# A change to a kernel

A Trainium2 kernel in Tile for eight cores. Each change is traced through the code before it is run; then its result is given, and at the end why.

## The inputs

From the reference program:

~~~python
kernel_name = 'mk_seq_postln_d1_jaxref_r4_5ff5ba'
~~~

The reference program's inputs, by name, type and shape, before any split over the cores:

~~~text
L0_attn_x: bfloat16 [4, 1024, 512]
L0_attn_wq: bfloat16 [512, 512]
L0_attn_bq: bfloat16 [512]
L0_attn_wk: bfloat16 [512, 512]
L0_attn_bk: bfloat16 [512]
L0_attn_wv: bfloat16 [512, 512]
L0_attn_bv: bfloat16 [512]
L0_attn_wo: bfloat16 [512, 512]
L0_attn_bo: bfloat16 [512]
L0_ffn_gate_w: bfloat16 [8, 512]
L0_ffn_w_gate: bfloat16 [8, 256, 512]
L0_ffn_w_up: bfloat16 [8, 256, 512]
L0_ffn_w_down: bfloat16 [8, 512, 256]
L0_ffn_sh_gate: bfloat16 [512, 512]
L0_ffn_sh_up: bfloat16 [512, 512]
L0_ffn_sh_down: bfloat16 [512, 512]
L0_ffn_se_gate_w: bfloat16 [1, 512]
~~~

## The kernel

This version passes the check below.

~~~python
import struct
import concourse.bass as bass
import concourse.tile as tile
from concourse import mybir
from concourse.kernels.custom_comms.mesh import tile_mesh_allgather_device, tile_mesh_alltoall_device
BF = mybir.dt.bfloat16
F32 = mybir.dt.float32
ACT = mybir.ActivationFunctionType
OP = mybir.AluOpType
AX = mybir.AxisListType
S_C = 3.2
SHIFT0 = 10.0
SAFE_LO, SAFE_HI = 1e-30, 1e30
MINUS1X2 = struct.unpack("<f", b"\x80\xbf\x80\xbf")[0]
def input_shard_spec():
    return {
        "L0_attn_x": (("core_a", "core_b"), None, None),
        "L0_attn_wq": ("hbm", None),
        "L0_attn_wk": ("hbm", None),
        "L0_attn_wv": ("hbm", None),
        "L0_attn_bq": ("hbm",),
    }
def kernel(tc, ins, outs):
    nc = tc.nc
    out = outs[0]
    x = ins["L0_attn_x"][0]
    pid = nc.partition_id()
    half = pid % 2
    peer = pid // 2 * 2 + (1 - half)
    with (
        tc.sbuf_pool(name="w", bufs=1) as wp,
        tc.sbuf_pool(name="a", bufs=1) as ap_,
        tc.sbuf_pool(name="wk", bufs=2) as wk,
        tc.psum_pool(name="ps", bufs=2) as psS,
        tc.psum_pool(name="pm", bufs=2) as psM,
        tc.psum_pool(name="pv", bufs=1) as psV,
    ):
        with tc.block(name="main", schedule_with_timeline_sim=True):
            def mm():
                return psM.tile([128, 512], F32, name="mm", tag="mm")
            def loadT(name, src2d, k, rows):
                t = wp.tile([128, k, rows], BF, name=name)
                nc.sync.dma_start_transpose(out=t[:], in_=src2d)
                return t
            xT = ap_.tile([128, 4, 1024], BF, name="xT")
            x_own = x[bass.ds(half * 512, 512), :]
            x_oth = x[bass.ds((1 - half) * 512, 512), :]
            wqT = loadT("wqT", ins["L0_attn_wq"][:, :], 4, 256)
            nc.sync.dma_start_transpose(out=xT[:, :, 0:512], in_=x_oth)
            wkT = loadT("wkT", ins["L0_attn_wk"][:, :], 4, 256)
            nc.sync.dma_start_transpose(out=xT[:, :, 512:1024], in_=x_own)
            wvT = loadT("wvT", ins["L0_attn_wv"][:, :], 4, 256)
            woT = wp.tile([128, 4, 512], BF, name="woT")
            wo = ins["L0_attn_wo"]
            nc.sync.dma_start_transpose(out=woT[:, 0:2, :], in_=wo[:, bass.ds(half * 256, 256)])
            nc.sync.dma_start_transpose(out=woT[:, 2:4, :], in_=wo[:, bass.ds((1 - half) * 256, 256)])
            shgT = loadT("shgT", ins["L0_ffn_sh_gate"][:, :], 4, 512)
            shuT = loadT("shuT", ins["L0_ffn_sh_up"][:, :], 4, 512)
            shdT = loadT("shdT", ins["L0_ffn_sh_down"][:, :], 4, 512)
            wgT = loadT("wgT", ins["L0_ffn_w_gate"][:, :, :].flatten_outer_dims(), 4, 2048)
            wuT = loadT("wuT", ins["L0_ffn_w_up"][:, :, :].flatten_outer_dims(), 4, 2048)
            wdT = loadT("wdT", ins["L0_ffn_w_down"][:, :, :].flatten_outer_dims(), 2, 4096)
            bqT = wp.tile([128, 2], BF, name="bqT")
            bvT = wp.tile([128, 4], BF, name="bvT")
            bv = ins["L0_attn_bv"]
            with nc.allow_non_contiguous_dma(reason="bias vectors"):
                nc.gpsimd.dma_start(out=bqT[:], in_=ins["L0_attn_bq"][:].rearrange("(j p) -> p j", p=128))
                for i, h0 in ((0, half), (2, 1 - half)):
                    nc.gpsimd.dma_start(out=bvT[:, i:i + 2],
                                        in_=bv[bass.ds(h0 * 256, 256)].rearrange("(j p) -> p j", p=128))
            bo = wp.tile([1, 512], BF, name="bo")
            nc.gpsimd.dma_start(out=bo[:], in_=ins["L0_attn_bo"][:].rearrange("(o c) -> o c", o=1))
            g9 = wp.tile([9, 512], BF, name="g9")
            nc.gpsimd.dma_start(out=g9[0:8, :], in_=ins["L0_ffn_gate_w"][:, :])
            nc.gpsimd.dma_start(out=g9[8:9, :], in_=ins["L0_ffn_se_gate_w"][:, :])
            xres = ap_.tile([128, 4, 512], BF, name="xres")
            nc.sync.dma_start(out=xres[:], in_=x_own.rearrange("(j p) c -> p j c", p=128))
            wz = wp.tile([128, 512], BF, name="wz")
            nc.vector.memset(wz[:], 0.0)
            pw = mm()
            for _ in range(16):
                nc.tensor.matmul(pw[:], lhsT=wz[:, 0:128], rhs=wz[:], start=True, stop=True)
            QA = ap_.tile([128, 2, 1024], BF, name="QA")
            QB = ap_.tile([128, 2, 1024], BF, name="QB")
            KA = ap_.tile([128, 2, 1024], BF, name="KA")
            KB = ap_.tile([128, 2, 1024], BF, name="KB")
            V = ap_.tile([128, 8, 8, 33], BF, name="V")
            warm = wp.tile([128, 1], F32, name="warm")
            nc.vector.memset(warm[:], 0.0)
            nc.scalar.activation(out=warm[:], in_=warm[:], func=ACT.Exp)
            mhalf = wp.tile([128, 1], F32, name="mhalf")
            nc.vector.memset(mhalf[:], -0.5)
            E = wp.tile([128, 128], BF, name="E")
            nc.vector.memset(E[:], 0.0)
            for src, dst in ((0, 32), (64, 96), (32, 0), (96, 64)):
                nc.vector.memset(E[src:src + 32, dst:dst + 1], S_C * S_C / 256.0)
            nc.vector.memset(V[:, :, :, 32:33], 1.0)
            for j0, j1 in ((0, 1), (1, 2)):
                for t, eng in ((KA, nc.vector), (KB, nc.gpsimd)):
                    for r in (32, 96):
                        eng.memset(t[r:r + 1, j0:j1, :].bitcast(F32), MINUS1X2)
            onesq = wp.tile([128, 128], BF, name="onesq")
            nc.vector.memset(onesq[:], 1.0)
            ones1 = wp.tile([1, 128], BF, name="ones1")
            nc.vector.memset(ones1[:], 1.0)
            identf = wp.tile([128, 128], F32, name="identf")
            ident = wp.tile([128, 128], BF, name="ident")
            nc.gpsimd.memset(identf[:], 0.0)
            nc.gpsimd.affine_select(out=identf[:], in_=identf[:], compare_op=OP.not_equal,
                                    fill=1.0, base=0, pattern=[[-1, 128]], channel_multiplier=1)
            nc.vector.tensor_copy(ident[:], identf[:])
            RS = 1.0 / 32.0 ** 0.5
            bqs = wp.tile([128, 2], F32, name="bqs")
            nc.vector.tensor_scalar(out=bqs[:], in0=bqT[:], scalar1=RS, scalar2=None, op0=OP.mult)
            ksum = ap_.tile([128, 4, 2], F32, name="ksum")
            kneg = ap_.tile([128, 4], F32, name="kneg")
            kss = ap_.tile([128, 4], F32, name="kss")
            Ejs, qsqs = {}, {}
            def k_proj(j):
                kr = wk.tile([128, 1024], BF, name="kraw")
                for hh in range(2):
                    p = mm()
                    for c in range(4):
                        nc.tensor.matmul(p[:], lhsT=wkT[:, c, j * 128:(j + 1) * 128],
                                         rhs=xT[:, c, hh * 512:(hh + 1) * 512],
                                         start=(c == 0), stop=(c == 3))
                    nc.scalar.activation(out=kr[:, hh * 512:(hh + 1) * 512], in_=p[:], func=ACT.Identity,
                                         accum_out=ksum[:, j, hh:hh + 1])
                nc.vector.tensor_scalar(out=kneg[:, j:j + 1], in0=ksum[:, j, 0:1], scalar1=ksum[:, j, 1:2],
                                        scalar2=-1.0 / 1024, op0=OP.add, op1=OP.mult)
                sqj = wk.tile([128, 256], BF, name="sqj")
                nc.scalar.activation(out=sqj[:], in_=kr[:, 0:256], func=ACT.Square,
                                     bias=kneg[:, j:j + 1], accum_out=kss[:, j:j + 1])
                Ej = wk.tile([128, 128], BF, name="Ej")
                nc.vector.tensor_scalar(out=Ej[:], in0=E[:], scalar1=kss[:, j:j + 1], scalar2=None, op0=OP.mult)
                for eng, dst, do, so in ((nc.vector, KA, 0, 0), (nc.vector, KA, 64, 64),
                                         (nc.vector, KB, 0, 32), (nc.vector, KB, 64, 96)):
                    eng.tensor_scalar(out=dst[do:do + 32, j, :], in0=kr[so:so + 32, :],
                                      scalar1=kneg[so:so + 32, j:j + 1], scalar2=None, op0=OP.add)
                Ejs[j] = Ej
            def k_shift(j, hh):
                p2 = mm()
                nc.tensor.matmul(p2[:], lhsT=Ejs[j][:], rhs=qsqs.pop((j, hh))[:], start=True, stop=True)
                sh = wk.tile([128, 512], F32, name="sh")
                nc.vector.tensor_scalar(out=sh[:].bitcast(mybir.dt.int32), in0=p2[:].bitcast(mybir.dt.int32),
                                        scalar1=0.5, scalar2=float(0x1FBD1DF5), op0=OP.mult, op1=OP.add)
                for dst, do, so in ((QA, 32, 32), (QA, 96, 96), (QB, 32, 0), (QB, 96, 64)):
                    nc.vector.tensor_scalar(out=dst[do:do + 1, j, hh * 512:(hh + 1) * 512], in0=sh[so:so + 1, :], scalar1=SHIFT0,
                                            scalar2=None, op0=OP.add)
            def q_proj(j, hh):
                p = mm()
                cols = slice(hh * 512, (hh + 1) * 512)
                for c in range(4):
                    nc.tensor.matmul(p[:], lhsT=wqT[:, c, j * 128:(j + 1) * 128], rhs=xT[:, c, cols],
                                     start=(c == 0), stop=(c == 3))
                qr = wk.tile([128, 512], BF, name="qraw", bufs=4)
                nc.scalar.activation(out=qr[:], in_=p[:], func=ACT.Identity, bias=bqs[:, j:j + 1], scale=RS)
                qsq = wk.tile([128, 512], BF, name="qsq", bufs=4)
                nc.vector.tensor_tensor(out=qsq[:], in0=qr[:], in1=qr[:], op=OP.mult)
                qsqs[j, hh] = qsq
                for dst, do, so in ((QA, 0, 0), (QA, 64, 64), (QB, 0, 32), (QB, 64, 96)):
                    nc.gpsimd.tensor_copy(dst[do:do + 32, j, cols], qr[so:so + 32, :])
            def v_proj(i, eng):
                p = mm()
                for k in range(2):
                    kt = 2 * i + k
                    for c in range(4):
                        nc.tensor.matmul(p[:, k * 256:(k + 1) * 256], lhsT=xT[:, c, kt * 128:(kt + 1) * 128],
                                         rhs=wvT[:, c, :], start=(c == 0 and k == 0), stop=(c == 3),
                                         skip_group_check=True)
                src_ = p[:].rearrange("p (k h d) -> p k h d", d=32, k=2)
                if eng == "act":
                    nc.scalar.copy(V[:, 2 * i:2 * i + 2, :, 0:32], src_)
                else:
                    nc.vector.tensor_copy(V[:, 2 * i:2 * i + 2, :, 0:32], src_)
            xresb = xres
            gT = wp.tile([128, 4, 9], BF, name="gT")
            def late_setup():
                p = mm()
                for c in range(4):
                    nc.tensor.matmul(p[:], lhsT=bvT[:, c:c + 1].to_broadcast([128, 128]), rhs=woT[:, c, :],
                                     start=(c == 0), stop=False)
                nc.tensor.matmul(p[:], lhsT=ones1[:], rhs=bo[:], start=False, stop=True)
                bob = ap_.tile([128, 512], F32, name="bob")
                nc.vector.tensor_copy(bob[:], p[:])
                for j in range(4):
                    nc.gpsimd.tensor_tensor(out=xresb[:, j, :], in0=xres[:, j, :], in1=bob[:], op=OP.add)
                pg = psM.tile([128, 4, 16], BF, name="pg", tag="mm")
                for c in range(4):
                    nc.tensor.transpose(pg[:, c, 0:9], g9[:, c * 128:(c + 1) * 128], ident[0:9, 0:9])
                nc.vector.tensor_copy(gT[:], pg[:, :, 0:9])
            of = out[:, :, :].flatten_outer_dims().rearrange("(r q p) c -> p q r c", q=4, p=128)
            ctxs = {}
            pending = []
            pvs = {}
            rcs = ap_.tile([128, 8, 8], F32, name="rcs")
            snd = [ap_.tile([128, 8, 256], BF, name="snd%d" % i) for i in range(2)]
            rcv = [ap_.tile([128, 8, 256], BF, name="rcv%d" % i) for i in range(2)]
            for t in snd:
                nc.gpsimd.memset(t[:].bitcast(F32), 0.0)
            for i, t in enumerate((woT, shgT, shuT, shdT, wgT, wuT, wdT)):
                nc.gpsimd.tensor_copy(rcv[0][:, 0, i:i + 1], t[:, 1, 0:1])
            def a_qk(pt, j, ab):
                QX, KX = ((QA, KA), (QB, KB))[ab]
                q0 = (pt % 2) * 512 + (pt // 2) * 128
                Ps = []
                for kh in range(2):
                    s = psS.tile([128, 2, 4, 128], F32, name="s", tag="s")
                    for k4 in range(4):
                        kt = kh * 4 + k4
                        for hd in range(2):
                            nc.tensor.matmul(
                                s[:, hd, k4, :],
                                lhsT=KX[64 * hd:64 * hd + 33, j, kt * 128:(kt + 1) * 128],
                                rhs=QX[64 * hd:64 * hd + 33, j, q0:q0 + 128],
                                start=True, stop=True)
                    P = wk.tile([128, 2, 4, 128], BF, name="P", bufs=6)
                    nc.scalar.activation(out=P[:], in_=s[:], func=ACT.Exp)
                    Ps.append(P)
                pending.append((pt, j, ab, Ps))
            def a_pv():
                pt, j, ab, Ps = pending.pop(0)
                if j == 0 and ab == 0:
                    pvs[0] = psV.tile([128, 8, 33], F32, name="pvacc", tag="pvacc")
                pv = pvs[0]
                for kh in range(2):
                    for hd in range(2):
                        head = 4 * j + ab + 2 * hd
                        for k4 in range(4):
                            kt = kh * 4 + k4
                            nc.tensor.matmul(pv[:, head, :], lhsT=Ps[kh][:, hd, k4, :],
                                             rhs=V[:, kt, head, :],
                                             start=(j == 0 and ab == 0 and kh == 0 and hd == 0 and k4 == 0),
                                             stop=(kt == 7), skip_group_check=True)
                if j == 1 and ab == 1:
                    c = pt // 2
                    rc = rcs[:, pt, :]
                    nc.vector.reciprocal(rc, pv[:, :, 32])
                    if pt % 2 == 0:
                        dst = snd[c % 2][:, bass.ds(peer, 1), :].rearrange("p o (h d) -> p (o h) d", d=32)
                    else:
                        ctxs[c] = wk.tile([128, 512], BF, name="ctx", bufs=3)
                        dst = ctxs[c][:, 0:256].rearrange("p (h d) -> p h d", d=32)
                    nc.vector.tensor_tensor(out=dst, in0=pv[:, :, 0:32],
                                            in1=rc.unsqueeze(2).to_broadcast([128, 8, 32]), op=OP.mult)
                    if pt % 2 == 0:
                        tile_mesh_alltoall_device(tc, rcv[c % 2][:], snd[c % 2][:],
                                                  replica_groups=[list(range(8))])
            def layernorm(dst, src, parts=1):
                st = wk.tile([128, nc.vector.BN_STATS_DIM], F32, name="st")
                nc.vector.bn_stats(out=st[:], in_=src)
                mv = wk.tile([128, nc.vector.BN_AGGR_DIM], F32, name="mv")
                nc.vector.bn_aggr(out=mv[:], in_=st[:])
                rs = wk.tile([128, 1], F32, name="rs")
                nc.vector.tensor_scalar(out=rs[:], in0=mv[:, 1:2], scalar1=1e-5, scalar2=None, op0=OP.add)
                nc.gpsimd.tensor_tensor(out=rs[:], in0=rs[:], in1=mhalf[:], op=OP.pow)
                w = 512 // parts
                for i in range(parts):
                    nc.vector.tensor_scalar(out=dst[:, i * w:(i + 1) * w], in0=src[:, i * w:(i + 1) * w],
                                            scalar1=mv[:, 0:1], scalar2=rs[:],
                                            op0=OP.subtract, op1=OP.mult)
            def transpose4(src):
                pt = psM.tile([128, 4, 128], BF, name="pt", tag="mm")
                for c in range(4):
                    nc.tensor.transpose(pt[:, c, :], src[:, c * 128:(c + 1) * 128], ident[:])
                t = wk.tile([128, 4, 128], BF, name="tT", bufs=4)
                nc.vector.tensor_copy(t[:], pt[:])
                return t
            def ffn_head(q, st):
                ctx = ctxs.pop(q)
                nc.vector.tensor_copy(ctx[:, 256:512].unsqueeze(1), rcv[q % 2][:, bass.ds(peer, 1), :])
                cT = transpose4(ctx[:])
                yield
                po = mm()
                for c in range(4):
                    nc.tensor.matmul(po[:], lhsT=cT[:, c, :], rhs=woT[:, c, :], start=(c == 0), stop=(c == 3))
                x1 = wk.tile([128, 512], F32, name="x1")
                nc.vector.tensor_tensor(out=x1[:], in0=po[:], in1=xresb[:, q, :], op=OP.add)
                x2 = wk.tile([128, 512], BF, name="x2")
                layernorm(x2[:], x1[:])
                yield
                x2T = transpose4(x2[:])
                yield
                pr = mm()
                for c in range(4):
                    nc.tensor.matmul(pr[:, 0:9], lhsT=x2T[:, c, :], rhs=gT[:, c, :], start=(c == 0), stop=(c == 3))
                sc = wk.tile([128, 9], F32, name="sc")
                nc.vector.tensor_copy(sc[:], pr[:, 0:9])
                top = wk.tile([128, 8], F32, name="top")
                nc.vector.max(top[:], sc[:, 0:8])
                nm = wk.tile([128, 1], F32, name="nm")
                nc.vector.tensor_scalar(out=nm[:], in0=top[:, 0:1], scalar1=-1.0, scalar2=None, op0=OP.mult)
                ex = wk.tile([128, 8], F32, name="ex")
                nc.scalar.activation(out=ex[:], in_=sc[:, 0:8], func=ACT.Exp, bias=nm[:])
                sg = wk.tile([128, 1], F32, name="sg")
                nc.scalar.activation(out=sg[:], in_=sc[:, 8:9], func=ACT.Tanh, scale=0.5)
                exm = wk.tile([128, 8], F32, name="exm")
                ssum = wk.tile([128, 1], F32, name="ssum")
                nc.vector.scalar_tensor_tensor(out=exm[:], in0=sc[:, 0:8], scalar=top[:, 1:2], in1=ex[:],
                                               op0=OP.is_ge, op1=OP.mult, accum_out=ssum[:])
                nc.vector.reciprocal(ssum[:], ssum[:])
                comb = wk.tile([128, 9], BF, name="comb")
                nc.vector.tensor_scalar(out=comb[:, 0:8], in0=exm[:], scalar1=ssum[:], scalar2=0.5,
                                        op0=OP.mult, op1=OP.mult)
                nc.vector.tensor_scalar(out=comb[:, 8:9], in0=sg[:], scalar1=0.25, scalar2=0.25,
                                        op0=OP.mult, op1=OP.add)
                st["x2"], st["x2T"], st["comb"] = x2, x2T, comb
                yield
                combB = wk.tile([128, 9, 128], BF, name="combB")
                for g0, n in ((5, 4), (1, 4), (0, 1)):
                    pb = mm()
                    for e in range(n):
                        nc.tensor.matmul(pb[:, e * 128:(e + 1) * 128],
                                         lhsT=comb[:, g0 + e:g0 + e + 1].to_broadcast([128, 128]),
                                         rhs=ident[:], start=(e == 0), stop=(e == n - 1), skip_group_check=True)
                    nc.vector.tensor_copy(combB[:, g0:g0 + n, :],
                                          pb[:, 0:n * 128].rearrange("p (e t) -> p e t", t=128))
                st["combB"] = combB
            def ffn_groups(q, st):
                x2T, combB = st["x2T"], st["combB"]
                y = psV.tile([128, 512], F32, name="y", tag="y")
                groups = [(8, 0), (8, 1)] + [(e, 0) for e in range(7, -1, -1)]
                hs = []
                def down(i, last):
                    e, k, h = hs[i]
                    for ht in range(2):
                        rhs = wdT[:, ht, e * 512:(e + 1) * 512] if e < 8 else shdT[:, 2 * k + ht, :]
                        nc.tensor.matmul(y[:], lhsT=h[:, ht, :], rhs=rhs,
                                         start=(i == 0 and ht == 0 and not tail), stop=(last and ht == 1))
                tail = q == 3
                lag = 2 if tail else 1
                if tail:
                    nc.tensor.matmul(y[:], lhsT=ident[:], rhs=st["x2"][:], start=True, stop=False)
                for i, (e, k) in enumerate(groups):
                    if i % 2 and (tail or (q == 2 and i >= 3)):
                        gu2 = psS.tile([128, 2, 2, 2, 128], F32, name="gu2", tag="s")
                        gu = gu2[:, 0]
                    else:
                        gu = psM.tile([128, 2, 2, 128], F32, name="gu", tag="mm")
                    for w, src in enumerate((wgT, wuT) if e < 8 else (shgT, shuT)):
                        base = e * 256 if e < 8 else k * 256
                        for ht in range(2):
                            for c in range(4):
                                nc.tensor.matmul(gu[:, w, ht, :],
                                                 lhsT=src[:, c, base + ht * 128: base + (ht + 1) * 128],
                                                 rhs=x2T[:, c, :], start=(w == 0 and c == 0 and ht == 0),
                                                 stop=(c == 3), skip_group_check=True)
                    th = wk.tile([128, 2, 128], BF, name="th", bufs=3)
                    nc.scalar.activation(out=th[:], in_=gu[:, 0], func=ACT.Tanh, scale=0.5)
                    a = wk.tile([128, 2, 128], BF, name="a_", bufs=3)
                    nc.vector.scalar_tensor_tensor(out=a[:], in0=th[:], scalar=1.0, in1=gu[:, 0],
                                                   op0=OP.add, op1=OP.mult)
                    b = wk.tile([128, 2, 128], BF, name="b_", bufs=3)
                    nc.vector.tensor_tensor(out=b[:], in0=a[:], in1=gu[:, 1], op=OP.mult)
                    h = wk.tile([128, 2, 128], BF, name="h_", bufs=3)
                    nc.vector.tensor_tensor(out=h[:], in0=b[:],
                                            in1=combB[:, e:e + 1, :].to_broadcast([128, 2, 128]), op=OP.mult)
                    hs.append((e, k, h))
                    if i >= lag:
                        down(i - lag, False)
                    yield
                for i in range(len(groups) - lag, len(groups)):
                    down(i, i == len(groups) - 1)
                mine = wk.tile([128, 512], BF, name="mine")
                if tail:
                    layernorm(mine[:], y[:], parts=2)
                else:
                    z = wk.tile([128, 512], F32, name="z")
                    nc.vector.tensor_tensor(out=z[:], in0=y[:], in1=st["x2"][:], op=OP.add)
                    layernorm(mine[:], z[:])
                parts = 2 if tail else 1
                w = 512 // parts
                every = wk.tile([128, parts, 8, w], BF, name="every")
                with tc.collective(replica_groups=[list(range(8))], shared_outs=[every[:]], sems=parts) as cc:
                    for i in range(parts):
                        cc.remote_dma_broadcast_einops(every[:, i], mine[:, i * w:(i + 1) * w],
                                                       remote_sem=cc.sems[i], repeat="R p f -> S p R f")
                    for i in range(parts):
                        cc.wait_inc(cc.sems[i], 16, acquire=[every[:, i]])
                for i in range(parts):
                    nc.sync.dma_start(out=of[:, q, :, i * w:(i + 1) * w], in_=every[:, i])
            def V2(*ks):
                for i in ks:
                    v_proj(i, "act" if i % 2 else "dve")
            astep = [0]
            def A():
                n = astep[0]
                if n >= 32:
                    if pending:
                        a_pv()
                    return False
                astep[0] += 1
                pt, r = divmod(n, 4)
                a_qk(pt, r // 2, r % 2)
                return True
            q_proj(0, 0)
            q_proj(1, 0)
            k_proj(0)
            k_shift(0, 0)
            k_proj(1)
            A()
            V2(0, 1)
            k_shift(1, 0)
            A()
            V2(2, 3)
            A()
            q_proj(0, 1)
            q_proj(1, 1)
            a_pv()
            A()
            a_pv()
            k_shift(0, 1)
            k_shift(1, 1)
            a_pv()
            for _ in range(5):
                A()
                a_pv()
            late_setup()
            def check_rows():
                ok1 = ap_.tile([128, 64], F32, name="ok1")
                okc = ap_.tile([128, 1], F32, name="okc")
                r = rcs[:].rearrange("p q h -> p (q h)")
                nc.vector.tensor_scalar(out=ok1[:], in0=r, scalar1=SAFE_LO, scalar2=None, op0=OP.is_ge)
                nc.vector.scalar_tensor_tensor(out=ok1[:], in0=r, scalar=SAFE_HI, in1=ok1[:],
                                               op0=OP.is_le, op1=OP.mult, accum_out=okc[:])
                okb = ap_.tile([128, 1], BF, name="okb")
                nc.vector.tensor_scalar(out=okb[:], in0=okc[:], scalar1=63.5, scalar2=None, op0=OP.is_ge)
                p = mm()
                nc.tensor.matmul(p[:, 0:1], lhsT=onesq[:], rhs=okb[:], start=True, stop=True)
                oks = ap_.tile([128, 16], BF, name="oks")
                nc.vector.tensor_scalar(out=oks[:], in0=p[:, 0:1].to_broadcast([128, 16]), scalar1=127.5,
                                        scalar2=None, op0=OP.is_ge)
                oka = ap_.tile([128, 8, 16], BF, name="oka")
                tile_mesh_allgather_device(tc, oka[:], oks[:], "R p f -> S p R f",
                                           replica_groups=[list(range(8))])
                okf = ap_.tile([1, 1], F32, name="okf")
                nc.vector.reduce_sum(out=okf[:], in_=oka[0:1, :, 0], axis=AX.X)
                oki = ap_.tile([1, 1], mybir.dt.int32, name="oki")
                nc.vector.tensor_copy(oki[:], okf[:])
                return oki
            sts = [{} for _ in range(4)]
            heads = [ffn_head(q, sts[q]) for q in range(4)]
            groups = [ffn_groups(q, sts[q]) for q in range(4)]
            def go(gens):
                while gens:
                    try:
                        next(gens[0])
                        return True
                    except StopIteration:
                        gens.pop(0)
                        return True
                return False
            hq, gq, gopen = [], [], 0
            credit = 0.0
            n = 0
            oki = None
            while len(groups) or gq or hq:
                step = astep[0]
                more = A()
                if n >= 1 and n % 8 == 1 and heads:
                    hq.append(heads.pop(0))
                if go(hq) is False and len(sts) and len(heads) + len(groups) < 8:
                    pass
                credit += 1.3
                if n % 8 == 7 and groups and n > 0:
                    gq.append(groups.pop(0))
                if credit >= 1 and gq:
                    go(gq)
                    credit -= 1
                if pending and (len(pending) > 1 or not more):
                    a_pv()
                while credit >= 1 and gq:
                    go(gq)
                    credit -= 1
                if not gq:
                    credit = min(credit, 1.0)
                n += 1
                if not more and not pending and oki is None:
                    oki = check_rows()
        nok = nc.values_load(oki[0:1, 0:1], min_val=0, max_val=8)
        with tc.If(nok < 8):
            for t in (QA, QB):
                for r in (32, 96):
                    nc.vector.memset(t[r:r + 1, :, :], 0.0)
            for q in range(8):
                for j in range(2):
                    for ab, (QX, KX) in enumerate(((QA, KA), (QB, KB))):
                        sel = wk.tile([128, 128], BF, name="sel")
                        nc.vector.memset(sel[:], 0.0)
                        for hd in range(2):
                            mx = wk.tile([128, 2], F32, name="mx")
                            for kh in range(2):
                                p = mm()
                                nc.tensor.matmul(p[:], lhsT=QX[64 * hd:64 * hd + 33, j, q * 128:(q + 1) * 128],
                                                 rhs=KX[64 * hd:64 * hd + 33, j, kh * 512:(kh + 1) * 512],
                                                 start=True, stop=True)
                                nc.vector.reduce_max(out=mx[:, kh:kh + 1], in_=p[:], axis=AX.X)
                            col = 64 * hd + 32
                            nc.vector.tensor_tensor(out=sel[:, col:col + 1], in0=mx[:, 0:1], in1=mx[:, 1:2],
                                                    op=OP.max)
                        p = mm()
                        nc.tensor.matmul(p[:, 0:128], lhsT=sel[:], rhs=ident[:], start=True, stop=True)
                        for r in (32, 96):
                            nc.vector.tensor_copy(QX[r:r + 1, j, q * 128:(q + 1) * 128], p[r:r + 1, 0:128])
            for q in range(4):
                for n in range(8):
                    a_qk(2 * q + n // 4, n // 2 % 2, n % 2)
                    a_pv()
                st = {}
                for _ in ffn_head(q, st):
                    pass
                for _ in ffn_groups(q, st):
                    pass
~~~

## The check

Each version is built for the chip and then run in the instruction-level simulator with its race detector on. The run must end, and the outputs must be finite and agree with the reference within bounds. A version can fail by a data race, a semaphore race, a deadlock, NaN or inf, wrong values, a read of memory that it has not written, or a refusal by the build. The simulator fills memory that was never written with NaN and refuses most reads of bytes that still belong to an earlier tile. Tile gives a tile its slot at its first write; tiles of one tag take their slots in the order in which the code first writes them, while other ready work may be reordered; a deadlock over slots is found when the kernel is built. The race detector takes semaphore waits and drains, with what follows from them, as order. Queue order serves between TensorE's matmuls and transposes, except in the row-tile case below; on another engine it does not order a compute instruction's write after an earlier compute instruction's read, whatever the distance. It also counts as data races, when nothing orders them, two engines on one PSUM bank and 32-partition quadrant, reads included; two matmuls from different row tiles of one tiling mode into one bank and quadrant; and two Pool instructions in which different Q7 cores both read or both write the same 16 partitions, the cores being counted from each operand's start partition. A wait on an engine's compute instruction covers its earlier compute instructions. Most reads of SBUF or PSUM bytes last written under another tensor's name are refused, padding included.

## Change 1, to the kernel above

~~~diff
--- before.py
+++ after.py
@@ -10,6 +10,7 @@
 AX = mybir.AxisListType
 S_C = 3.2
 SHIFT0 = 10.0
+CAP = 64
 SAFE_LO, SAFE_HI = 1e-30, 1e30
 MINUS1X2 = struct.unpack("<f", b"\x80\xbf\x80\xbf")[0]
 def input_shard_spec():
@@ -101,14 +102,20 @@
                         eng.memset(t[r:r + 1, j0:j1, :].bitcast(F32), MINUS1X2)
             onesq = wp.tile([128, 128], BF, name="onesq")
             nc.vector.memset(onesq[:], 1.0)
+            ltri = wp.tile([128, 128], BF, name="ltri")
+            nc.gpsimd.memset(ltri[:], 1.0)
+            nc.gpsimd.affine_select(out=ltri[:], in_=ltri[:], compare_op=OP.is_ge,
+                                    fill=0.0, base=0, pattern=[[1, 128]], channel_multiplier=-1)
+            iotaf = wp.tile([128, CAP], F32, name="iotaf")
+            nc.gpsimd.iota(iotaf[:], pattern=[[1, CAP]], base=1, channel_multiplier=0,
+                           allow_small_or_imprecise_dtypes=True)
+            keys = ap_.tile([128, 4, 8], F32, name="keys")
             ones1 = wp.tile([1, 128], BF, name="ones1")
             nc.vector.memset(ones1[:], 1.0)
-            identf = wp.tile([128, 128], F32, name="identf")
             ident = wp.tile([128, 128], BF, name="ident")
-            nc.gpsimd.memset(identf[:], 0.0)
-            nc.gpsimd.affine_select(out=identf[:], in_=identf[:], compare_op=OP.not_equal,
+            nc.gpsimd.memset(ident[:], 0.0)
+            nc.gpsimd.affine_select(out=ident[:], in_=ident[:], compare_op=OP.not_equal,
                                     fill=1.0, base=0, pattern=[[-1, 128]], channel_multiplier=1)
-            nc.vector.tensor_copy(ident[:], identf[:])
             RS = 1.0 / 32.0 ** 0.5
             bqs = wp.tile([128, 2], F32, name="bqs")
             nc.vector.tensor_scalar(out=bqs[:], in0=bqT[:], scalar1=RS, scalar2=None, op0=OP.mult)
@@ -141,7 +148,7 @@
             def k_shift(j, hh):
                 p2 = mm()
                 nc.tensor.matmul(p2[:], lhsT=Ejs[j][:], rhs=qsqs.pop((j, hh))[:], start=True, stop=True)
-                sh = wk.tile([128, 512], F32, name="sh")
+                sh = wk.tile([128, 512], F32, name="sh", bufs=4)
                 nc.vector.tensor_scalar(out=sh[:].bitcast(mybir.dt.int32), in0=p2[:].bitcast(mybir.dt.int32),
                                         scalar1=0.5, scalar2=float(0x1FBD1DF5), op0=OP.mult, op1=OP.add)
                 for dst, do, so in ((QA, 32, 32), (QA, 96, 96), (QB, 32, 0), (QB, 96, 64)):
@@ -175,6 +182,7 @@
                     nc.vector.tensor_copy(V[:, 2 * i:2 * i + 2, :, 0:32], src_)
             xresb = xres
             gT = wp.tile([128, 4, 9], BF, name="gT")
+            gTs = wp.tile([128, 4, 9], BF, name="gTs")
             def late_setup():
                 p = mm()
                 for c in range(4):
@@ -189,6 +197,10 @@
                 for c in range(4):
                     nc.tensor.transpose(pg[:, c, 0:9], g9[:, c * 128:(c + 1) * 128], ident[0:9, 0:9])
                 nc.vector.tensor_copy(gT[:], pg[:, :, 0:9])
+                nc.vector.tensor_copy(gTs[:], pg[:, :, 0:9])
+                for a, b in ((0, 1), (1, 0)):
+                    nc.vector.tensor_copy(gTs[:, :, 0:8].rearrange("p c (k t) -> p c k t", t=2)[:, :, :, a],
+                                          pg[:, :, 0:8].rearrange("p c (k t) -> p c k t", t=2)[:, :, :, b])
             of = out[:, :, :].flatten_outer_dims().rearrange("(r q p) c -> p q r c", q=4, p=128)
             ctxs = {}
             pending = []
@@ -266,7 +278,19 @@
                 t = wk.tile([128, 4, 128], BF, name="tT", bufs=4)
                 nc.vector.tensor_copy(t[:], pt[:])
                 return t
-            def ffn_head(q, st):
+            def send(q, mine):
+                parts = 2 if q == 3 else 1
+                w = 512 // parts
+                every = wk.tile([128, parts, 8, w], BF, name="every")
+                with tc.collective(replica_groups=[list(range(8))], shared_outs=[every[:]], sems=parts) as cc:
+                    for i in range(parts):
+                        cc.remote_dma_broadcast_einops(every[:, i], mine[:, i * w:(i + 1) * w],
+                                                       remote_sem=cc.sems[i], repeat="R p f -> S p R f")
+                    for i in range(parts):
+                        cc.wait_inc(cc.sems[i], 16, acquire=[every[:, i]])
+                for i in range(parts):
+                    nc.sync.dma_start(out=of[:, q, :, i * w:(i + 1) * w], in_=every[:, i])
+            def ffn_head(q, st, sparse):
                 ctx = ctxs.pop(q)
                 nc.vector.tensor_copy(ctx[:, 256:512].unsqueeze(1), rcv[q % 2][:, bass.ds(peer, 1), :])
                 cT = transpose4(ctx[:])
@@ -276,14 +300,15 @@
                     nc.tensor.matmul(po[:], lhsT=cT[:, c, :], rhs=woT[:, c, :], start=(c == 0), stop=(c == 3))
                 x1 = wk.tile([128, 512], F32, name="x1")
                 nc.vector.tensor_tensor(out=x1[:], in0=po[:], in1=xresb[:, q, :], op=OP.add)
-                x2 = wk.tile([128, 512], BF, name="x2")
+                x2 = wk.tile([128, 512], BF, name="x2", bufs=3)
                 layernorm(x2[:], x1[:])
                 yield
                 x2T = transpose4(x2[:])
                 yield
+                gw = gTs if sparse and q % 2 else gT
                 pr = mm()
                 for c in range(4):
-                    nc.tensor.matmul(pr[:, 0:9], lhsT=x2T[:, c, :], rhs=gT[:, c, :], start=(c == 0), stop=(c == 3))
+                    nc.tensor.matmul(pr[:, 0:9], lhsT=x2T[:, c, :], rhs=gw[:, c, :], start=(c == 0), stop=(c == 3))
                 sc = wk.tile([128, 9], F32, name="sc")
                 nc.vector.tensor_copy(sc[:], pr[:, 0:9])
                 top = wk.tile([128, 8], F32, name="top")
@@ -305,8 +330,39 @@
                 nc.vector.tensor_scalar(out=comb[:, 8:9], in0=sg[:], scalar1=0.25, scalar2=0.25,
                                         op0=OP.mult, op1=OP.add)
                 st["x2"], st["x2T"], st["comb"] = x2, x2T, comb
+                combB = wk.tile([128, 9, 128], BF, name="combB")
+                st["combB"] = combB
+                if sparse:
+                    mask = wk.tile([128, 8], BF, name="mask")
+                    nc.vector.tensor_scalar(out=mask[:], in0=sc[:, 0:8], scalar1=top[:, 1:2], scalar2=None,
+                                            op0=OP.is_ge)
+                    pp = mm()
+                    nc.tensor.matmul(pp[:, 0:8], lhsT=ltri[:], rhs=mask[:], start=True, stop=False,
+                                     skip_group_check=True)
+                    nc.tensor.matmul(pp[:, 128:256], lhsT=comb[:, 8:9].to_broadcast([128, 128]),
+                                     rhs=ident[:], start=False, stop=True, skip_group_check=True)
+                    nc.vector.tensor_tensor(out=keys[:, q, :], in0=pp[:, 0:8], in1=mask[:], op=OP.mult)
+                    nc.vector.tensor_copy(combB[:, 8, :], pp[:, 128:256])
+                    yield
+                    G = wk.tile([128, 512], BF, name="G", tag="qsq", bufs=4)
+                    Gv = G[:].rearrange("p (e s) -> p e s", s=CAP)
+                    nc.vector.tensor_tensor(out=Gv, in0=iotaf[:].unsqueeze(1).to_broadcast([128, 8, CAP]),
+                                            in1=keys[:, q, :].unsqueeze(2).to_broadcast([128, 8, CAP]),
+                                            op=OP.is_equal)
+                    Gw = wk.tile([128, 512], BF, name="Gw", tag="qsq", bufs=4)
+                    nc.vector.tensor_tensor(out=Gw[:].rearrange("p (e s) -> p e s", s=CAP), in0=Gv,
+                                            in1=comb[:, 0:8].unsqueeze(2).to_broadcast([128, 8, CAP]),
+                                            op=OP.mult)
+                    st["G"] = G
+                    yield
+                    pt = psM.tile([128, 4, 128], BF, name="pt", tag="mm")
+                    for c in range(4):
+                        nc.tensor.transpose(pt[:, c, :], Gw[:, c * 128:(c + 1) * 128], ident[:])
+                    S = wk.tile([128, 512], BF, name="S", tag="qraw", bufs=4)
+                    nc.vector.tensor_copy(S[:], pt[:].rearrange("p a b -> p (a b)"))
+                    st["S"] = S
+                    return
                 yield
-                combB = wk.tile([128, 9, 128], BF, name="combB")
                 for g0, n in ((5, 4), (1, 4), (0, 1)):
                     pb = mm()
                     for e in range(n):
@@ -315,7 +371,6 @@
                                          rhs=ident[:], start=(e == 0), stop=(e == n - 1), skip_group_check=True)
                     nc.vector.tensor_copy(combB[:, g0:g0 + n, :],
                                           pb[:, 0:n * 128].rearrange("p (e t) -> p e t", t=128))
-                st["combB"] = combB
             def ffn_groups(q, st):
                 x2T, combB = st["x2T"], st["combB"]
                 y = psV.tile([128, 512], F32, name="y", tag="y")
@@ -368,17 +423,98 @@
                     z = wk.tile([128, 512], F32, name="z")
                     nc.vector.tensor_tensor(out=z[:], in0=y[:], in1=st["x2"][:], op=OP.add)
                     layernorm(mine[:], z[:])
-                parts = 2 if tail else 1
-                w = 512 // parts
-                every = wk.tile([128, parts, 8, w], BF, name="every")
-                with tc.collective(replica_groups=[list(range(8))], shared_outs=[every[:]], sems=parts) as cc:
-                    for i in range(parts):
-                        cc.remote_dma_broadcast_einops(every[:, i], mine[:, i * w:(i + 1) * w],
-                                                       remote_sem=cc.sems[i], repeat="R p f -> S p R f")
-                    for i in range(parts):
-                        cc.wait_inc(cc.sems[i], 16, acquire=[every[:, i]])
-                for i in range(parts):
-                    nc.sync.dma_start(out=of[:, q, :, i * w:(i + 1) * w], in_=every[:, i])
+                send(q, mine)
+            def glu(src, base, rhs, gu):
+                for w in range(2):
+                    for ht in range(2):
+                        for c in range(4):
+                            nc.tensor.matmul(gu[:, w, ht, :],
+                                             lhsT=src[w][:, c, base + ht * 128: base + (ht + 1) * 128],
+                                             rhs=rhs(c), start=(w == 0 and c == 0 and ht == 0),
+                                             stop=(c == 3), skip_group_check=True)
+                th = wk.tile([128, 2, 128], BF, name="th", bufs=3)
+                nc.scalar.activation(out=th[:], in_=gu[:, 0], func=ACT.Tanh, scale=0.5)
+                a = wk.tile([128, 2, 128], BF, name="a_", bufs=3)
+                nc.vector.scalar_tensor_tensor(out=a[:], in0=th[:], scalar=1.0, in1=gu[:, 0],
+                                               op0=OP.add, op1=OP.mult)
+                b = wk.tile([128, 2, 128], BF, name="b_", bufs=3)
+                nc.vector.tensor_tensor(out=b[:], in0=a[:], in1=gu[:, 1], op=OP.mult)
+                return b
+            def shared(q, st):
+                hs = []
+                for k in range(2):
+                    gu = psM.tile([128, 2, 2, 128], F32, name="gu", tag="mm")
+                    b = glu((shgT, shuT), k * 256, lambda c: st["x2T"][:, c, :], gu)
+                    h = wk.tile([128, 2, 128], BF, name="h_", bufs=3)
+                    nc.vector.tensor_tensor(out=h[:], in0=b[:],
+                                            in1=st["combB"][:, 8:9, :].to_broadcast([128, 2, 128]), op=OP.mult)
+                    hs.append(h)
+                    yield
+                y = psV.tile([128, 512], F32, name="y", tag="y")
+                for i in range(4):
+                    nc.tensor.matmul(y[:], lhsT=hs[i // 2][:, i % 2, :], rhs=shdT[:, i, :],
+                                     start=(i == 0), stop=(i == 3))
+                z = wk.tile([128, 512], F32, name="z", tag="sh", bufs=4)
+                nc.vector.tensor_tensor(out=z[:], in0=y[:], in1=st["x2"][:], op=OP.add)
+                st["z"] = z
+            def routed(p):
+                s0, s1 = sts[2 * p], sts[2 * p + 1]
+                G0 = s0["G"][:].rearrange("p (k t s) -> p k t s", t=2, s=CAP)
+                G1 = s1["G"][:].rearrange("p (k t s) -> p k t s", t=2, s=CAP)
+                xg = xT
+                for c in range(4):
+                    ps = psS.tile([128, 2, 512], F32, name="xgp", tag="s")
+                    for b in range(2):
+                        o = ps[:, b, :].rearrange("p (k t h s) -> p k t h s", k=2, t=2, s=CAP)
+                        for i, (x2, G, j, t, h) in enumerate(
+                                ((s0["x2"], G0, 0, 0, 0), (s0["x2"], G0, 1, 1, 1),
+                                 (s1["x2"], G1, 0, 1, 0), (s1["x2"], G1, 1, 0, 1))):
+                            nc.tensor.matmul(o[:, :, t, h, :], lhsT=x2[:, c * 128:(c + 1) * 128],
+                                             rhs=G[:, 2 * b:2 * b + 2, j, :], start=(i == 0), stop=(i == 3),
+                                             skip_group_check=True)
+                    src = ps[:].rearrange("p a b -> p (a b)")
+                    if c % 2:
+                        nc.vector.tensor_copy(xg[:, c, :], src)
+                    else:
+                        nc.scalar.copy(xg[:, c, :], src)
+                    yield
+                yb = [wqT, wkT, wvT, wk.tile([128, 1024], BF, name="yb", tag="kraw")]
+                yb = [t[:].rearrange("p c f -> p (c f)") if i < 3 else t[:] for i, t in enumerate(yb)]
+                ye = [yb[e // 2][:, (e % 2) * 512:(e % 2 + 1) * 512] for e in range(8)]
+                hs = {}
+                def down(e):
+                    h = hs.pop(e)
+                    y = psV.tile([128, 512], F32, name="y", tag="y")
+                    for ht in range(2):
+                        nc.tensor.matmul(y[:], lhsT=h[:, ht, :], rhs=wdT[:, ht, e * 512:(e + 1) * 512],
+                                         start=(ht == 0), stop=(ht == 1))
+                    nc.scalar.copy(ye[e], y[:])
+                for e in range(8):
+                    if p == 1 and e % 2:
+                        gu2 = psS.tile([128, 2, 2, 2, 128], F32, name="gu2", tag="s")
+                        gu = gu2[:, 0]
+                    else:
+                        gu = psM.tile([128, 2, 2, 128], F32, name="gu", tag="mm")
+                    hs[e] = glu((wgT, wuT), e * 256, lambda c: xg[:, c, e * 128:(e + 1) * 128], gu)
+                    if e > 0:
+                        down(e - 1)
+                    yield
+                down(7)
+                yield
+                ps = psS.tile([128, 2, 512], F32, name="cmb", tag="s")
+                for k in range(4):
+                    for r, lo, e in ((0, 0, 2 * k), (1, 64, 2 * k), (0, 64, 2 * k + 1), (1, 0, 2 * k + 1)):
+                        S = sts[2 * p + r]["S"]
+                        nc.tensor.matmul(ps[:, r, :], lhsT=S[lo:lo + 64, k * 128:(k + 1) * 128],
+                                         rhs=ye[e][lo:lo + 64, :], start=(k == 0 and e == 0),
+                                         stop=(e == 7), skip_group_check=True)
+                for r in range(2):
+                    q = 2 * p + r
+                    z = sts[q]["z"]
+                    nc.vector.tensor_tensor(out=z[:], in0=ps[:, r, :], in1=z[:], op=OP.add)
+                    mine = wk.tile([128, 512], BF, name="mine")
+                    layernorm(mine[:], z[:], parts=2 if q == 3 else 1)
+                    send(q, mine)
             def V2(*ks):
                 for i in ks:
                     v_proj(i, "act" if i % 2 else "dve")
@@ -423,8 +559,14 @@
                 nc.vector.tensor_scalar(out=ok1[:], in0=r, scalar1=SAFE_LO, scalar2=None, op0=OP.is_ge)
                 nc.vector.scalar_tensor_tensor(out=ok1[:], in0=r, scalar=SAFE_HI, in1=ok1[:],
                                                op0=OP.is_le, op1=OP.mult, accum_out=okc[:])
+                okk = ap_.tile([128, 32], F32, name="okk")
+                okd = ap_.tile([128, 1], F32, name="okd")
+                nc.vector.tensor_scalar(out=okk[:], in0=keys[:].rearrange("p q e -> p (q e)"),
+                                        scalar1=CAP + 0.5, scalar2=None, op0=OP.is_le)
+                nc.vector.reduce_sum(out=okd[:], in_=okk[:], axis=AX.X)
+                nc.vector.tensor_tensor(out=okd[:], in0=okd[:], in1=okc[:], op=OP.add)
                 okb = ap_.tile([128, 1], BF, name="okb")
-                nc.vector.tensor_scalar(out=okb[:], in0=okc[:], scalar1=63.5, scalar2=None, op0=OP.is_ge)
+                nc.vector.tensor_scalar(out=okb[:], in0=okd[:], scalar1=95.5, scalar2=None, op0=OP.is_ge)
                 p = mm()
                 nc.tensor.matmul(p[:, 0:1], lhsT=onesq[:], rhs=okb[:], start=True, stop=True)
                 oks = ap_.tile([128, 16], BF, name="oks")
@@ -439,8 +581,11 @@
                 nc.vector.tensor_copy(oki[:], okf[:])
                 return oki
             sts = [{} for _ in range(4)]
-            heads = [ffn_head(q, sts[q]) for q in range(4)]
-            groups = [ffn_groups(q, sts[q]) for q in range(4)]
+            def chunk(q):
+                yield from ffn_head(q, sts[q], True)
+                yield
+                yield from shared(q, sts[q])
+            cq, rq = [], []
             def go(gens):
                 while gens:
                     try:
@@ -448,35 +593,26 @@
                         return True
                     except StopIteration:
                         gens.pop(0)
-                        return True
                 return False
-            hq, gq, gopen = [], [], 0
-            credit = 0.0
             n = 0
             oki = None
-            while len(groups) or gq or hq:
-                step = astep[0]
+            while True:
                 more = A()
-                if n >= 1 and n % 8 == 1 and heads:
-                    hq.append(heads.pop(0))
-                if go(hq) is False and len(sts) and len(heads) + len(groups) < 8:
-                    pass
-                credit += 1.3
-                if n % 8 == 7 and groups and n > 0:
-                    gq.append(groups.pop(0))
-                if credit >= 1 and gq:
-                    go(gq)
-                    credit -= 1
+                if n % 8 == 1 and n // 8 < 4:
+                    cq.append(chunk(n // 8))
+                go(cq)
+                if n == 16 or (n > 26 and not cq and n // 8 >= 3 and not rq and n < 1000):
+                    rq.append(routed(0 if n == 16 else 1))
+                    if n > 16:
+                        n = 1000
+                go(rq)
                 if pending and (len(pending) > 1 or not more):
                     a_pv()
-                while credit >= 1 and gq:
-                    go(gq)
-                    credit -= 1
-                if not gq:
-                    credit = min(credit, 1.0)
                 n += 1
-                if not more and not pending and oki is None:
+                if n > 1000 and oki is None:
                     oki = check_rows()
+                if n > 1000 and not rq:
+                    break
         nok = nc.values_load(oki[0:1, 0:1], min_val=0, max_val=8)
         with tc.If(nok < 8):
             for t in (QA, QB):
@@ -507,7 +643,7 @@
                     a_qk(2 * q + n // 4, n // 2 % 2, n % 2)
                     a_pv()
                 st = {}
-                for _ in ffn_head(q, st):
+                for _ in ffn_head(q, st, False):
                     pass
                 for _ in ffn_groups(q, st):
                     pass
~~~

### Trace

1. The diff in order.
 - `CAP = 64` is added. Setup gains `ltri`, `iotaf`, `keys`; `identf` goes and `ident` is built directly in BF on GpSimd.
 - `sh` gets `bufs=4`; `gTs` is a copy of `gT` with expert pairs swapped.
 - `send` is factored out of `ffn_groups`.
 - `ffn_head` gets `sparse`: `x2` with 3 slots, `mask`, `pp`, `G`/`Gw` on tag `qsq`, `S` on tag `qraw`.
 - New `glu`, `shared` (`z` on tag `sh`, `y` in psV) and `routed` (`xgp`/`cmb` on PSUM tag `s`, with `xT`, `wqT`, `wkT`, `wvT` and a `kraw` tile reused).
 - `check_rows` adds a capacity count; the driver loop is rewritten with `cq`/`rq`; the fallback passes `False`.

2. Setup. `memset` and `affine_select` on `ident` and `ltri` run on GpSimd in SBUF from partition 0, so each Q7 core keeps its own 16 partitions. With `pattern=[[1,128]]` and multiplier -1, `ltri[p,t]` is 1 where t-p >= 0, so `ltri.T @ mask` is an inclusive rank. `iotaf` runs 1..64 and is written before any read. No fault.

3. Does SBUF still fit? Bytes per partition, small tiles padded to 32.
 - `wp`: 6144 + 16384 + 49152 + 64 + 3072 + 64 + 1024 + 128 + (256+256+96) = 76640.
 - `ap_`: 52352 before, plus `keys` 128, `okk` 128, `okd` 32 = 52640.
 - `wk`: `kraw` 4096, `sqj` 1024, `Ej` 512, `sh` 8192, `qraw` 4096, `qsq` 4096, `P` 12288, `ctx` 3072, `st`/`mv`/`rs` 192, `tT` 4096, `x1` 4096, `x2` 3072, `sc` and seven small tags 576, `combB` 4608, four GLU tags 6144, `mine` 2048, `z` 4096, `every` 16384, `sel`/`mx`/`mask` 640 = 83328.
 - Total 212608 against about 208 KiB (about 212,800): about 200 bytes to spare on the printed tiles. The Trainium skill gives about 208 KiB usable; memory inside the collective helpers is not printed. Narrow, but it fits on what is shown.

4. PSUM: tag `s` is 2 slots of 4 KiB (4 banks), `mm` 2 banks, `pvacc` and `y` one each: 8 banks, unchanged. `xgp` and `cmb` are also 4 KiB.

5. `gTs`: the full copy covers column 8, then `(a,b)` = (0,1) and (1,0) swap the pairs out of `pg`. For odd q, gate index 2k means expert 2k+1.

6. `pp`: the first matmul starts the bank and writes columns 0:8; the second, `start=False`, writes 128:256, whose bits that start cleared, so it overwrites. Both are K=128, so there is one row tile. `keys` = rank × mask; unselected tokens hold 0, which no `iotaf` value equals.

7. Driver by hand. `chunk(0)` joins at n=1 and takes yields 1..8 at n=1..8, ending at n=9, where `go` falls through to `chunk(1)`. `chunk(1)` ends at n=17 and `chunk(2)` starts. `routed(0)` starts at n=16; `sts[1]["G"]` and `["S"]` were set around n=13 and n=14, so no KeyError. `sts[1]["z"]` comes at n=17, well before the combine. `routed(1)` starts only when `cq` and `rq` are empty, so its entries exist too.

8. Can slots deadlock? `qsq` holds G0, Gw0, G1, Gw1; G2 comes around n=21, after the gathers of n=16..19 were written, so G0 frees. `x2` of chunk 3 (about n=26) wants the slot of chunk 0, last read in the same gathers and in `shared(0)`. `S` takes four `qraw` slots and `z` four `sh` slots. `combB` is released by `shared` before its third use. The cycle does not close.

9. Reused tiles: `xg = xT` is written at n=16 onward, and its projections come earlier in the code, so Tile's write-after-read waits cover it. `wqT`, `wkT`, `wvT` are not read as weights afterward, and the fallback uses QA/KA, not `xT`. Each stays under its own name.

10. Gather indices: `o[:, :, t, h, :]` places even chunk j=0 at (t0,h0), j=1 at (t1,h1); odd chunk j=0 (expert 2k+1) at (t1,h0), j=1 (expert 2k) at (t0,h1). All four cover the bank's 512 columns, all with K=128. The start on i=0 clears the bank, and the others overwrite their own disjoint columns. Correct.

11. Combine indices: `S` for slice k holds gate index 2k in rows 0:64 and 2k+1 in rows 64:128. r=0 pairs lo=0 with e=2k and lo=64 with 2k+1; r=1 pairs lo=64 with e=2k and lo=0 with 2k+1. They match the halves of step 10, and starts fall on (0,0,e=0) and (1,64,e=0), one per bank. The arithmetic is right.

12. Which row tiles do these matmuls use? `lhsT=S[lo:lo+64, ...]`, `rhs=ye[e][lo:lo+64, :]` have K=64, starting at partition 0 or 64: row tiles 0 and 64 of one 64-row mode. The output `ps[:, r, :]` is 512 fp32, exactly one bank, all four quadrants. For k=0 the order is (bank 0, row 0), (bank 1, row 64), (bank 0, row 64), (bank 1, row 0). So bank 0 gets row tile 0 and then row tile 64.

13. Does anything order the two? The matmul between them writes the other bank and adds no completion wait. Operand waits are on the DVE copy of `S` and the ACT copies of `ye`; the copies of `ye` follow the `down` matmuls, and neither follows the earlier combine matmul. At k=3 the wait for `ye[7]` is again on ACT, whose source is `down(7)`. Nothing makes TensorE wait for its own (0,0) matmul. The Trainium skill's PSUM page says different row tiles may not access one bank at once and that software must synchronise them; Tile gives two TensorE instructions queue order only, which does not serve across row tiles.

14. Contrast with `a_qk`: its 33-row operands at 0 and 64 write `s[:, hd, ...]`, 2 KiB per `hd`, so each row tile has its own bank. The combine breaks that separation for every k, in both banks.

15. Remaining places: `check_rows` threshold 95.5 = 64 + 32 - 0.5 is consistent; `keys` of all four chunks are written before it.

16. Forecast: no build refusal is found, though space is tight by 384 bytes plus unprinted helpers. The combine in `routed` is met on every schedule: row tiles 0 and 64 accumulate in one bank and quadrant with no wait. A data race is expected.

Verdict before the run: it fails with a data race (chance of passing: 6 in 100).

### Result

The version failed with a data race.

~~~text
concourse.bass_interp.WorkerRaceCondition: Worker process crashed during simulation: 1 (exit code 1), 2 (exit code 1), 3 (exit code 1), 4 (exit code 1), 5 (exit code 1), 6 (exit code 1), 7 (exit code 1), 8 (exit code 1)
Worker 1 raised bass_rust.PsumBankConflict: PSUM bank conflict (core 0): PE WRITE(cmb_2403) and the earlier PE WRITE(cmb_2403) both use PSUM bank 0, partitions 0-31, and nothing orders them: the earlier instruction is PE instruction #2748 and engine PE is only synchronized with PE instructions through #2678. PSUM collision: two Tensor Engine matmuls from different row tiles (stationary operands at SBUF partitions 0 and 64, tiling mode 64x128) write the same PSUM bank quadrant (partitions 0-127 and 0-127) without ordering. The PE array runs different row tiles of one tiling mode concurrently; o [cut]
Prior Instruction I-2404 :  PE Matmult out=[dt.float32@cmb_2403_set:[[1024, 128], [1, 512]]] in=[dt.bfloat16@wqT_121_set:[[1024, 64], [1, 512]], dt.bfloat16@S_1095_set:[[512, 64], [1, 128]]] start_tensor_calc=True stop_tensor_calc=False tile_size=(64, 128) tile_position=(0, 0) ldweights=False  layer=timed_kernel
Current Instruction I-2406 :  PE Matmult out=[dt.float32@cmb_2403_set:[[1024, 128], [1, 512]]] in=[dt.bfloat16@wqT_121_set+66048:[[1024, 64], [1, 512]], dt.bfloat16@S_1095_set+32768:[[512, 64], [1, 128]]] start_tensor_calc=False stop_tensor_calc=False tile_size=(64, 128) tile_position=(64, 0) ldweights=False  layer=timed_kernel
Prior Instruction Traceback:
File "kernel.py", line 608, in kernel
go(rq)
File "kernel.py", line 592, in go
next(gens[0])
File "kernel.py", line 508, in routed
nc.tensor.matmul(ps[:, r, :], lhsT=S[lo:lo + 64, k * 128:(k + 1) * 128],
~~~

## Trying a fix

Steps 12 and 13 found this. I-2404 is k=0, r=0 at `tile_position=(0, 0)`; I-2406, reading `wqT_121_set+66048` (row 64 of `ye[1]`), is the later write to that bank at (64, 0). Both write `cmb_2403`. A repair needs one row tile per bank; full-height K=128 operands supply it.

~~~diff
--- before.py
+++ after.py
@@ -489,5 +489,6 @@
                         nc.tensor.matmul(y[:], lhsT=h[:, ht, :], rhs=wdT[:, ht, e * 512:(e + 1) * 512],
                                          start=(ht == 0), stop=(ht == 1))
-                    nc.scalar.copy(ye[e], y[:])
+                    nc.scalar.copy(ye[e][0:64, :], y[0:64, :])
+                    nc.scalar.copy(ye[e ^ 1][64:128, :], y[64:128, :])
                 for e in range(8):
                     if p == 1 and e % 2:
@@ -504,9 +505,8 @@
                 ps = psS.tile([128, 2, 512], F32, name="cmb", tag="s")
                 for k in range(4):
-                    for r, lo, e in ((0, 0, 2 * k), (1, 64, 2 * k), (0, 64, 2 * k + 1), (1, 0, 2 * k + 1)):
+                    for r in range(2):
                         S = sts[2 * p + r]["S"]
-                        nc.tensor.matmul(ps[:, r, :], lhsT=S[lo:lo + 64, k * 128:(k + 1) * 128],
-                                         rhs=ye[e][lo:lo + 64, :], start=(k == 0 and e == 0),
-                                         stop=(e == 7), skip_group_check=True)
+                        nc.tensor.matmul(ps[:, r, :], lhsT=S[:, k * 128:(k + 1) * 128],
+                                         rhs=ye[2 * k + r], start=(k == 0), stop=(k == 3))
                 for r in range(2):
                     q = 2 * p + r
~~~

Swapping the lower halves of each expert pair puts the rows of chunk r into `ye[2 * k + r]`, in the order of the rows of `S`. Each bank then takes four K=128 matmuls from one row tile, which queue order serves. No tile or byte is added; `down` gains one ACT copy. What remains is a hidden fault after the first combine, in `send` or `routed(1)`, or values off through the bf16 rounding of `ye`. Passing is more likely than not. Chance of passing: 77 in 100.

The patched version passed the check.

The run confirms that the combine was the fault and that no other stops the check; the patched version was not run on a chip. The patch cures it: each bank takes four K=128 matmuls. It gives up `down`'s single ACT copy of `y`, now two half copies, and the combine's half-height matmuls. "A repair needs one row tile per bank" is too strong: a wait between the row tiles would also order them.

## Why change 1 failed

Rule, from the Trainium skill's PSUM page and the check: row tiles of one tiling mode may run concurrently, so queue order does not order their writes to one bank and quadrant. Before the change, `down` used 128-row operands, and `a_qk` gave each `hd` its own bank.

A chip could meet this fault: that page measured error 1004 for such writes at four or more fp32 columns, and here there are 512.

The trace in hindsight. Steps 12 and 13 decided it. Step 14's contrast with `a_qk` holds. Recounted: 212608 bytes and about 200 spare, the yields at n=1..8, `G` at n=13, `S` at n=14. Step 3 left memory inside the collective helpers open, and step 8 judged that no slot cycle closes; the simulation started, so the build accepted both. Steps 10 and 11 matched gather and combine indices; the patched version keeps that pairing of experts and chunks, and its values agreed with the reference. No second fault appeared.

To carry over. When a change puts matmul operands on different row tiles, such as partition halves at 0 and 64, and both matmuls write one PSUM bank and quadrant, check whether a wait orders the two; queue order does not.
